# Per-group column table re-laid with the side half delayed by one or two groups, and the column loads of both layers reordered around it

A Trainium2 kernel in raw Bass, reviewed for correctness before it was run.

## The reference

~~~python
import numpy as np
import jax
import jax.numpy as jnp
def _softmax(x, axis=-1):
    return jax.nn.softmax(x, axis=axis)
def _gelu(x):
    return jax.nn.gelu(x, approximate=True)
def _silu(x):
    return jax.nn.silu(x)
def _sigmoid(x):
    return jax.nn.sigmoid(x)
def _layernorm(x, axis=-1, eps=1e-05):
    m = jnp.mean(x, axis=axis, keepdims=True)
    v = jnp.var(x, axis=axis, keepdims=True)
    return (x - m) / jnp.sqrt(v + eps)
def _scatter_add(tgt, idx, src, axis=0):
    return tgt.at[idx].add(src)
def _segment_sum(src, seg, n):
    return jax.ops.segment_sum(src, seg, n)
kernel_name = 'mk_gnn_resnorm_d2_gnn_r8_f874ca'
def setup_inputs(seed: int=0):
    np.random.seed(seed)
    _w = jnp.asarray
    def _rec_inputs():
        import jax
        import jax.numpy as jnp
        _gk = jax.random.key(seed)
        x = -0.000202 + 1 * jax.random.normal(jax.random.fold_in(_gk, 1), (12500, 128), jnp.float32)
        src = jax.random.randint(jax.random.fold_in(_gk, 2), (200000,), 0, 12500, jnp.int32)
        dst = jax.random.randint(jax.random.fold_in(_gk, 3), (200000,), 0, 12500, jnp.int32)
        _o = jnp.argsort(dst, stable=True)
        src = src[_o]
        dst = dst[_o]
        edge_attr_64 = 0.000167468 + 1.0002 * jax.random.normal(jax.random.fold_in(_gk, 11), (200000, 64), jnp.float32)
        return (x, src, dst, edge_attr_64)
    x, src, dst, edge_attr_64 = _rec_inputs()
    def _L0_gnn_setup():
        import jax, jax.numpy as jnp
        import numpy as np
        N_NODES = 6250
        N_EDGES = 100000
        D_IN = 128
        D_OUT = 128
        key = jax.random.key(seed)
        ks = jax.random.split(key, 6)
        x = jax.random.normal(ks[0], (N_NODES, D_IN), dtype=jnp.float32)
        edge_index = jax.random.randint(ks[1], (2, N_EDGES), 0, N_NODES, dtype=jnp.int32)
        s1 = 1.0 / np.sqrt(2 * D_IN)
        s2 = 1.0 / np.sqrt(D_IN)
        W1 = jax.random.normal(ks[2], (2 * D_IN, D_IN), dtype=jnp.float32) * s1
        b1 = jnp.zeros((D_IN,), dtype=jnp.float32)
        W2 = jax.random.normal(ks[3], (D_IN, 1), dtype=jnp.float32) * s2
        b2 = jnp.zeros((1,), dtype=jnp.float32)
        Wl = jax.random.normal(ks[4], (D_IN, D_OUT), dtype=jnp.float32) * s2
        bl = jnp.zeros((D_OUT,), dtype=jnp.float32)
        return {'x': x, 'edge_index': edge_index, 'W1': W1, 'b1': b1, 'W2': W2, 'b2': b2, 'Wl': Wl, 'bl': bl}
    _L0_gnn_all = _L0_gnn_setup()
    _L0_gnn_in = {k: v for k, v in _L0_gnn_all.items() if k in ('W1', 'b1', 'W2', 'b2', 'Wl', 'bl')}
    del _L0_gnn_all
    def _L1_gnn_setup():
        import jax, jax.numpy as jnp
        import numpy as np
        N = 5000
        E = 80000
        ND = 128
        ED = 64
        LN_EPS = 1e-05
        key = jax.random.key(seed)
        ks = jax.random.split(key, 16)
        s = lambda k, shape, fan_in: jax.random.normal(k, shape, dtype=jnp.float32) * (1.0 / np.sqrt(fan_in))
        return {'node_features': jax.random.normal(ks[0], (N, ND), dtype=jnp.float32), 'edge_indices': jax.random.randint(ks[1], (2, E), 0, N, dtype=jnp.int32), 'edge_features': jax.random.normal(ks[2], (E, ED), dtype=jnp.float32), 'W1': s(ks[3], (2 * ND + ED, ND), 2 * ND + ED), 'b1': jnp.zeros((ND,), jnp.float32), 'ln_g': jnp.ones((ND,), jnp.float32), 'ln_b': jnp.zeros((ND,), jnp.float32), 'W2': s(ks[4], (ND, ND), ND), 'b2': jnp.zeros((ND,), jnp.float32), 'gate_w': s(ks[5], (ED, 1), ED), 'gate_b': jnp.zeros((1,), jnp.float32), 'W_ih': s(ks[6], (3 * ND, ND), ND), 'b_ih': jnp.zeros((3 * ND,), jnp.float32), 'W_hh': s(ks[7], (3 * ND, ND), ND), 'b_hh': jnp.zeros((3 * ND,), jnp.float32)}
    _L1_gnn_all = _L1_gnn_setup()
    _L1_gnn_in = {k: v for k, v in _L1_gnn_all.items() if k in ('W1', 'b1', 'ln_g', 'ln_b', 'W2', 'b2', 'gate_w', 'gate_b', 'W_ih', 'b_ih', 'W_hh', 'b_hh')}
    del _L1_gnn_all
    return {'x': x, 'src': src, 'dst': dst, 'edge_attr_64': edge_attr_64, 'L0_gnn_W1': _L0_gnn_in['W1'], 'L0_gnn_b1': _L0_gnn_in['b1'], 'L0_gnn_W2': _L0_gnn_in['W2'], 'L0_gnn_b2': _L0_gnn_in['b2'], 'L0_gnn_Wl': _L0_gnn_in['Wl'], 'L0_gnn_bl': _L0_gnn_in['bl'], 'L1_gnn_W1': _L1_gnn_in['W1'], 'L1_gnn_b1': _L1_gnn_in['b1'], 'L1_gnn_ln_g': _L1_gnn_in['ln_g'], 'L1_gnn_ln_b': _L1_gnn_in['ln_b'], 'L1_gnn_W2': _L1_gnn_in['W2'], 'L1_gnn_b2': _L1_gnn_in['b2'], 'L1_gnn_gate_w': _L1_gnn_in['gate_w'], 'L1_gnn_gate_b': _L1_gnn_in['gate_b'], 'L1_gnn_W_ih': _L1_gnn_in['W_ih'], 'L1_gnn_b_ih': _L1_gnn_in['b_ih'], 'L1_gnn_W_hh': _L1_gnn_in['W_hh'], 'L1_gnn_b_hh': _L1_gnn_in['b_hh']}
def reference(x, src, dst, edge_attr_64, L0_gnn_W1, L0_gnn_b1, L0_gnn_W2, L0_gnn_b2, L0_gnn_Wl, L0_gnn_bl, L1_gnn_W1, L1_gnn_b1, L1_gnn_ln_g, L1_gnn_ln_b, L1_gnn_W2, L1_gnn_b2, L1_gnn_gate_w, L1_gnn_gate_b, L1_gnn_W_ih, L1_gnn_b_ih, L1_gnn_W_hh, L1_gnn_b_hh):
    import jax
    import jax.numpy as jnp
    def _L0_gnn_ref(x, edge_index, W1, b1, W2, b2, Wl, bl):
        import jax, jax.numpy as jnp
        import numpy as np
        N_NODES = 6250
        N_EDGES = 100000
        D_IN = 128
        D_OUT = 128
        row, col = (edge_index[0], edge_index[1])
        n, d = x.shape
        xc = x[row]
        xn = x[col]
        h = jax.nn.relu(xc @ W1[:d] + xn @ W1[d:] + b1)
        mask = jax.nn.sigmoid(h @ W2 + b2)[:, 0]
        seg_sum = jax.ops.segment_sum(mask, row, num_segments=n)
        w = mask / (seg_sum[row] + 1e-09)
        agg = jax.ops.segment_sum(w[:, None] * xn, row, num_segments=n)
        deg = jax.ops.segment_sum(jnp.ones_like(mask), row, num_segments=n)
        out_emb = jnp.where((deg > 0)[:, None], 0.5 * x + 0.5 * agg, x)
        return jax.nn.relu(out_emb @ Wl + bl)
    def _L1_gnn_ref(node_features, edge_indices, edge_features, W1, b1, ln_g, ln_b, W2, b2, gate_w, gate_b, W_ih, b_ih, W_hh, b_hh):
        import jax, jax.numpy as jnp
        import numpy as np
        N = 5000
        E = 80000
        ND = 128
        ED = 64
        LN_EPS = 1e-05
        src, dst = (edge_indices[0], edge_indices[1])
        edge_inputs = jnp.concatenate([node_features[src], node_features[dst], edge_features], axis=1)
        h = edge_inputs @ W1 + b1
        mu = jnp.mean(h, axis=-1, keepdims=True)
        var = jnp.var(h, axis=-1, keepdims=True)
        h = (h - mu) * jax.lax.rsqrt(var + LN_EPS) * ln_g + ln_b
        h = jax.nn.relu(h)
        messages = h @ W2 + b2
        gate = jax.nn.sigmoid(edge_features @ gate_w + gate_b)
        messages = messages * gate
        agg = jax.ops.segment_sum(messages, dst, num_segments=node_features.shape[0])
        gi = agg @ W_ih.T + b_ih
        gh = node_features @ W_hh.T + b_hh
        i_r, i_z, i_n = jnp.split(gi, 3, axis=1)
        h_r, h_z, h_n = jnp.split(gh, 3, axis=1)
        r = jax.nn.sigmoid(i_r + h_r)
        z = jax.nn.sigmoid(i_z + h_z)
        n = jnp.tanh(i_n + r * h_n)
        return (1.0 - z) * n + z * node_features
    edge_index = jnp.stack([src, dst])
    x = _layernorm(x + _L0_gnn_ref(x, edge_index, L0_gnn_W1, L0_gnn_b1, L0_gnn_W2, L0_gnn_b2, L0_gnn_Wl, L0_gnn_bl), axis=-1)
    x = _layernorm(x + _L1_gnn_ref(x, edge_index, edge_attr_64, L1_gnn_W1, L1_gnn_b1, L1_gnn_ln_g, L1_gnn_ln_b, L1_gnn_W2, L1_gnn_b2, L1_gnn_gate_w, L1_gnn_gate_b, L1_gnn_W_ih, L1_gnn_b_ih, L1_gnn_W_hh, L1_gnn_b_hh), axis=-1)
    return x
_drawn_inputs = setup_inputs
def setup_inputs(seed=0):
    import zlib
    import numpy as np
    out = dict(_drawn_inputs(seed))
    spreads = {'L0_gnn_b1': (0.0, 0.8),
     'L0_gnn_bl': (0.0, 0.1),
     'L1_gnn_b1': (0.0, 0.1),
     'L1_gnn_ln_g': (1.0, 0.2),
     'L1_gnn_ln_b': (0.0, 0.1),
     'L1_gnn_b2': (0.0, 0.1),
     'L1_gnn_b_ih': (0.0, 0.521),
     'L1_gnn_b_hh': (0.0, 0.641)}
    factors = {}
    for name, (base, spread) in spreads.items():
        noise = np.random.default_rng([zlib.crc32(name.encode()), seed]).standard_normal(out[name].shape)
        drawn = base * np.exp(spread * noise) if base else spread * noise
        out[name] = jnp.asarray(drawn.astype(out[name].dtype))
    for name, factor in factors.items():
        out[name] = (out[name] * factor).astype(out[name].dtype)
    return out
~~~

## The kernel before

This version passed the check below.

Parts that the change does not touch are left out, as marked.

~~~python
from contextlib import ExitStack, contextmanager
import concourse.bass as bass
from concourse import mybir
from concourse.alu_op_type import AluOpType as ALU
ACT = mybir.ActivationFunctionType
F32 = mybir.dt.float32
BF16 = mybir.dt.bfloat16
I32 = mybir.dt.int32
I16 = mybir.dt.int16
P = 128
N = 12500
E = 200000
D = 128
DE = 64
TILES = -(-N // P)
LASTROWS = N - (TILES - 1) * P
CHUNKS = -(-E // P)
BLOCKS = -(-(CHUNKS + TILES - 1) // P)
STEPS = BLOCKS * P
G = 8
R = 4
GROUPS = STEPS // G
BODIES = GROUPS // R
ROW = 2048
KEYROWS = ROW
EP = 125
EC = E // EP
BASE = 1 << 28
LOW = (1 << 14) - 1
PAD = BASE | (LOW << 14)
# ... lines 31 to 37 left out
def part_semaphores(nc):
    held = []
    def sem(name):
        held.append(nc.alloc_semaphore(name))
# ... lines 42 to 85 left out
def weights_work(nc, s, ins, ctx, turn):
    sb = lambda name, shape, dt: ctx.enter_context(nc.sbuf_tensor(name, shape, dt))
# ... lines 88 to 179 left out
QUARTER = ROW // 4
# ... lines 181 to 270 left out
def prepare_stage(nc, s, ins):
    with ExitStack() as ctx:
        sb = lambda name, shape, dt: ctx.enter_context(nc.sbuf_tensor(name, shape, dt))
# ... lines 274 to 284 left out
        turn = ctx.enter_context(nc.psum_tensor("turn", [P, 16, P], F32))
        xtp = ctx.enter_context(nc.psum_tensor("xtp", [P, 2, 4, P], F32))
        abp = ctx.enter_context(nc.psum_tensor("abp", [P, 2, 2, 2 * D], F32))
# ... lines 288 to 297 left out
        NG = TILES // 2
# ... lines 299 to 440 left out
def regroup_stage(nc, s, ins):
    with ExitStack() as ctx:
        sb = lambda name, shape, dt: ctx.enter_context(nc.sbuf_tensor(name, shape, dt))
# ... lines 444 to 448 left out
        turn = ctx.enter_context(nc.psum_tensor("turn_again", [P, 16, P], F32))
        count = ctx.enter_context(nc.psum_tensor("falls_counted", [P, 512], F32))
# ... lines 451 to 455 left out
        done, left = sorted_at()
        def unsorted(engine, kind):
            engine.wait_ge(flag_made, 1)
            return load_values(nc, kind, s.unsorted[0:1, 0:1], 1)[0]
        with nc.Block() as block:
            @block.sync
            def _(sp):
                with sp.If(unsorted(sp, mybir.EngineType.SP)):
# ... lines 464 to 473 left out
                    with sp.Fori(0, CHUNKS - 1) as c:
# ... lines 475 to 477 left out
                        sp.dma_start(flat[bass.ds(c * P, P), :], key[:, :]).then_inc(moved, 16)
                        sp.dma_start(s.grouped_features[bass.ds(c * P, P), :], features[:, :]).then_inc(moved, 16)
                        sp.wait_ge(moved, c * 32 + 32)
                        sp.sem_inc(go_sp, 1)
                    sp.dma_start(edge[:, :], s.order[E - P:E, :]).then_inc(edge_in, 16)
                    sp.wait_ge(fetched, CHUNKS * 32)
                    sp.dma_start(flat[CHUNKS * P - 64:CHUNKS * P, :], key[64:P, :]).then_inc(moved, 16)
                    sp.dma_start(s.grouped_features[E - P:E, :], features[:, :]).then_inc(moved, 16)
                    sp.wait_ge(moved, CHUNKS * 32)
            @block.gpsimd
# ... lines 488 to 500 left out
            def _(pe):
                nc.tensor.matmul(count[0:1, 0:1], s.falls[:, :], s.sign[:, 0:1],
                                 start=True, stop=True).then_inc(counted, 1)
                with pe.If(unsorted(pe, mybir.EngineType.PE)):
                    sort_on_tensor(nc, pe, keys, turn, s.ident_f, sort_dve, sort_turn, sort_evac, lambda level: None)
# ... lines 506 to 534 left out
def schedule_stage(nc, s):
    LAYERS = (0, 1)
    OFFSET = 2048
    with ExitStack() as ctx:
        def sb(name, shape, dt):
            return [ctx.enter_context(nc.sbuf_tensor(f"{name}_{l}", shape, dt)) for l in LAYERS]
# ... lines 541 to 550 left out
        ranked, told = sb("ranked", [TILES, TILES], BF16), sb("told", [TILES, 3], BF16)
        past, inside = sb("past", [TILES, STEPS], BF16), sb("inside", [TILES, STEPS], BF16)
        chunk_f, chunk_of = sb("chunk_f", [P, BLOCKS], F32), sb("chunk_of", [P, BLOCKS], I32)
        rows = sb("rows", [P, BLOCKS, P], I32)
        stepkey, side = sb("stepkey", [P, STEPS], F32), sb("side", [P, STEPS], I32)
        tile_i, order_i = sb("tile_i", [BLOCKS, P], I16), sb("order_i", [1, TILES], I16)
        columns = sb("columns_sb", [P, GROUPS, 2, G], I32)
        one = lambda name, shape, dt: ctx.enter_context(nc.sbuf_tensor(name, shape, dt))
        side_rows = one("side_rows", [P, BLOCKS, P], I32)
        edge_i, chunk_x = one("edge_i", [BLOCKS, P], I16), one("chunk_x", [P, BLOCKS], F32)
        tile_x, ne, eq = sb("tile_x", [P, BLOCKS], F32), sb("ne", [BLOCKS, 16, G], F32), sb("eq", [BLOCKS, 16, G], F32)
        by_group, rank_in, mid, mids = (sb(n, [BLOCKS, 16, G], F32) for n in ("by_group", "rank_in", "mid", "mids"))
        second, most = sb("second", [BLOCKS, 16, 1], F32), sb("most", [BLOCKS, 16, 1], F32)
# ... lines 564 to 568 left out
        counted = ctx.enter_context(nc.psum_tensor("counted", [P, 4, 512], F32))
        few = [ctx.enter_context(nc.psum_tensor(f"few_{l}", [P, 512], F32)) for l in LAYERS]
# ... lines 571 to 576 left out
        turned = ctx.enter_context(nc.psum_tensor("keys_turned", [P, 2, 4, P], F32))
# ... lines 578 to 590 left out
        with nc.Block() as block:
            @block.sync
            def _(sp):
# ... lines 594 to 603 left out
                    sp.wait_ge(sides[l], 11)
                    sp.dma_start(s.place_in_bank[l].rearrange("a (b n) -> (a b) n", b=BLOCKS),
                                 place_in_bank[l].rearrange("b g k -> b (g k)")).then_inc(stored[l], 16)
                    sp.dma_start(s.few_tiles[l].rearrange("a (b n) -> (a b) n", b=BLOCKS),
                                 few_tiles[l].rearrange("b g k -> b (g k)")).then_inc(stored[l], 16)
                def columns_out(l):
                    sp.wait_ge(made[l], 2 * len(quads))
                    sp.dma_start(s.columns[l][:, :, :, :], columns[l][:, :, :, :]).then_inc(stored[l], 16)
                    sp.wait_ge(rows_made[l], 2 * len(quads))
                    sp.dma_start(s.place_rows[l].rearrange("(b p) e -> p b e", p=P),
                                 place_rows[l][:, :, :]).then_inc(stored[l], 16)
                order_out(0)
                tiles_out(0)
# ... lines 617 to 625 left out
            def _(pool):
                for l, keys in enumerate((s.keys0, s.keys1)):
                    pool.wait_ge(chunk_made[l], 1)
                    for b in range(BLOCKS):
                        pool.indirect_dma_start(
                            out=rows[l][:, b, :], out_offset=None, in_=keys[:, :],
                            in_offset=bass.IndirectOffsetOnAxis(ap=chunk_of[l][:, b:b + 1], axis=0),
                        ).then_inc(rows_in[l][b // 4], 16)
            @block.tensor
            def _(pe):
# ... lines 636 to 648 left out
                def list_steps(l):
# ... lines 650 to 654 left out
                    nc.tensor.matmul(order_ps[l], told[l][:, 0:1], ranked[l][:, :],
                                     start=True, stop=True).then_inc(listed_up[l], 1)
                def turn_tiles(l):
                    pe.wait_ge(tile_copied[l], 1)
                    if l == 1:
                        pe.wait_ge(chunk_copied, 1)
                        nc.tensor.transpose(chunk_turned, chunk_x[:, :], s.ident_f[:, :]).then_inc(chunk_up, 1)
                    nc.tensor.transpose(tile_turned[l], tile_x[l][:, :], s.ident_f[:, :]).then_inc(tile_up[l], 1)
                def count_steps(l):
                    if l:
                        pe.wait_ge(made[0], 2 * len(quads))
                    for b, w in enumerate(widths):
                        last = nc.tensor.matmul(counted[:, b, 0:w], tile_sq[0:TILES, :],
                                                inside[l][:, b * 512:b * 512 + w], start=True, stop=True)
                    last.then_inc(counted_up[l], 1)
                def turn_keys(l, quad):
                    b, e = quads[quad]
                    n = l * len(quads) + quad
                    pe.wait_ge(rows_in[l][quad], 16 * (e - b))
                    if n >= 2:
                        pe.wait_ge(evac, n - 1)
# ... lines 676 to 696 left out
            def _(dve):
                dve.tensor_copy(tile_sq[:, :], s.part_f[:, :]).then_inc(setup, 1)
                dve.memset(ones_sq[:, :], 1.0)
                dve.tensor_scalar(is_last[:, :], s.part_f[0:TILES, 0:1], float(TILES - 1), float(1 << 20),
                                  ALU.is_equal, ALU.mult).then_inc(setup, 1)
                for l in LAYERS:
                    dve.memset(ended[l][:, :, 0:1], 0.0)
                dve.wait_ge(setup, 2)
                dve.tensor_tensor(part_big[:, :], is_last[:, :], s.part_f[0:TILES, 0:1], ALU.add).then_inc(setup, 1)
                def end_tiles(l):
                    dve.wait_ge(last_in[l], 16)
                    dve.tensor_scalar(ends_i[l][:, :], lastkey[l][:, :], 21, 127,
                                      ALU.logical_shift_right, ALU.bitwise_and).then_inc(chain[l], 1)
                    dve.wait_ge(chain[l], 1)
# ... lines 711 to 805 left out
                def split_keys(l, quad):
# ... lines 807 to 812 left out
                    if l == 1:
                        dve.wait_ge(rows_made[0], 2 * len(quads))
                    dve.tensor_scalar(side_rows[:, b:e, :], rows[l][:, b:e, :], 14, LOW,
                                      ALU.logical_shift_right, ALU.bitwise_and).then_inc(rows_made[l], 1)
# ... lines 817 to 819 left out
                    dve.tensor_scalar(columns[l][:, groups, 0, :],
                                      stepkey[l].bitcast(I32)[:, cut].rearrange("p (g k) -> p g k", k=G), LOW, None,
                                      ALU.bitwise_and).then_inc(made[l], 1)
                    dve.wait_ge(rows_made[l], 2 * quad + 1)
                    tile = by_block[l][:, b:e, 0:1].to_broadcast([P, e - b, P])
                    dve.scalar_tensor_tensor(place_rows[l][:, b:e, :], tile, -float(P), side_rows[:, b:e, :],
                                             ALU.mult, ALU.add).then_inc(rows_made[l], 1)
                    dve.wait_ge(sided[l], quad + 1)
                    dve.wait_ge(counted_up[l], 1)
                    dve.scalar_tensor_tensor(
                        columns[l].bitcast(F32)[:, groups, 1, :],
                        counted[:, quad, 0:(e - b) * P].rearrange("p (g k) -> p g k", k=G), -float(P),
                        side[l][:, cut].rearrange("p (g k) -> p g k", k=G), ALU.mult, ALU.add).then_inc(made[l], 1)
                end_tiles(0)
                size_tiles(0)
                rank_tiles(0)
                list_chunks(0)
# ... lines 837 to 851 left out
PAIRS = TILES // 2
START0, START1 = 19, 18
FILL = 9
THREE, TWO = 40, 76
assert THREE % R == 0 and THREE * G > 3 * TILES and TWO % R == 0 and TWO * G > 6 * (TILES - 1)
assert TILES % 2 == 0
def loop_slots(engine, steps, nodes, last):
    def body(o, most=0):
        for q in range(R):
            steps(o * R + q, q, o, most=most)
            nodes(o * R + q, q, o)
    body(0)
    with engine.Fori(1, 4) as o:
        for q in range(R):
            steps(o * R + q, q, o, early=True)
    for o in range(4, THREE // R + 2):
        body(o)
    with engine.Fori(THREE // R + 2, TWO // R) as o:
        body(o, 3)
# ... lines 871 to 888 left out
def later(i, n):
    return not isinstance(i, int) or i >= n
def has(g, back):
    return not isinstance(g, int) or 0 <= g - back < GROUPS
def used(g, n):
    return not isinstance(g, int) or g >= n
def layer0_stage(nc, s, ins):
    W = D + 1
    LAST = START0 + 4 * (PAIRS - 1) + 15
    with ExitStack() as ctx:
        sb = lambda name, shape, dt: ctx.enter_context(nc.sbuf_tensor(name, shape, dt))
        ps = lambda name, shape, dt: ctx.enter_context(nc.psum_tensor(name, shape, dt))
# ... lines 901 to 951 left out
        x1T_made, x1T_evac, cd_made, c_made, near_made = (
            sem("x1T_made"), sem("x1T_evac"), sem("cd_made"), sem("c_made"), sem("near_made"))
        def tile_pair(engine, i):
            if isinstance(i, int) and i == PAIRS - 1:
                return load_values(nc, engine, tile_order[0:1, 2 * i:2 * i + 1], TILES - 2) + (TILES - 1,)
            return load_values(nc, engine, tile_order[0:1, bass.ds(i * 2, 2)], TILES - 2)
        with nc.Block() as block:
            @block.sync
            def _(sp):
                def load_cols(g, q):
                    sp.dma_start(cols[q][:, :, :].rearrange("p a k -> p (a k)"),
                                 s.columns[0].rearrange("p g a k -> p (g a k)")[:, bass.ds(g * (2 * G), 2 * G)]
                                 ).then_inc(cols_in[q], 16)
                def load_spread(g, q):
                    row = s.place_rows[0].rearrange("s e -> (s e)").rearrange("(a n) -> a n", a=1)
                    sp.dma_start(spread[q][:, :], row[:, bass.ds(g * (G * P), G * P)].to_broadcast([P, G * P])
# ... lines 968 to 972 left out
                def load_x(i, there, done, padded):
                    tiles = tile_pair(mybir.EngineType.SP, i)
                    for t in range(2):
# ... lines 976 to 979 left out
                        sp.dma_start(there[rows, t, :], rows_of(ins["x"], tiles[t], last_one)).then_inc(done, 16)
                def store_tiles(i, table, made, done):
                    tiles = tile_pair(mybir.EngineType.SP, i)
                    for t in range(2):
                        tile = tiles[t] * P
                        there = table[tile:tile + P, :] if isinstance(tile, int) else table[bass.ds(tile, P), :]
                        sp.dma_start(there, made[:, t, :]).then_inc(done, 16)
                for q in range(R):
                    load_cols(q, q)
# ... lines 989 to 1017 left out
                sp.dma_start(next1.whh[:, :], s.whh[:, :]).then_inc(next1.w_in, 16)
                sp.dma_start(next1.bias[:, :], s.row_parts[:, 4 * D:8 * D]).then_inc(next1.w_in, 16)
                sp.dma_start(next1.fold_row[:, :],
                             s.plain_rows[:, 2 * D:6 * D].to_broadcast([P, 4 * D])).then_inc(next1.w_in, 16)
                sp.wait_ge(steps_in, 64)
                def steps(g, q, o, early=False, most=0):
                    if not has(g, 0) or not used(g, R):
                        return
                    sp.wait_ge(hotT_made, (o - 1) * R + q + 1)
                    sp.sem_inc(sp_go, 1)
                    load_spread(g, q)
                    sp.wait_ge(hotw_made, (o - 1) * (2 * R) + 2 * q + 2)
                    sp.sem_inc(sp_go, 1)
                    sp.wait_ge(rows_in[q], o * (16 * G))
                    sp.sem_inc(sp_go, 1)
                    load_cols(g, q)
                def nodes(g, q, o):
                    i = pair_at(START0, q, o, 2)
                    if i is not None:
                        if later(i, 1):
                            sp.wait_ge(mixed_made, i)
                            sp.sem_inc(sp_go, 1)
# ... lines 1040 to 1066 left out
            def _(pool):
                for q in range(R):
                    nc.gpsimd.memset(bx[q][:, :, 2 * D:2 * D + 1], 1.0).then_inc(zeroed, 1)
                def gather(q):
                    for k in range(G):
                        pool.indirect_dma_start(
                            out=bx[q][:, k, 0:2 * D], out_offset=None, in_=s.bx[:, :],
                            in_offset=bass.IndirectOffsetOnAxis(ap=cols[q][:, 0, k:k + 1], axis=0),
                        ).then_inc(rows_in[q], 16)
                for q in range(R):
                    pool.wait_ge(cols_in[q], 16)
                    gather(q)
                with pool.Fori(1, BODIES) as o:
                    for q in range(R):
                        pool.wait_ge(cols_in[q], o * 16 + 16)
                        pool.wait_ge(scattered, (o - 1) * (3 * R) + 3 * q + 3)
                        pool.sem_inc(issue, 1)
# ... lines 1084 to 1089 left out
            def _(pe):
                pe.wait_ge(zeroed, R + 1)
                pe.wait_ge(steps_in, 64)
                pe.wait_ge(w_in, 64)
                def steps(g, q, o, early=False, most=0):
                    if has(g, 0):
                        par = q % 2
# ... lines 1097 to 1100 left out
                    if has(g, 0):
                        pe.wait_ge(hotT_made, g + 1)
                        for half in range(2):
                            if used(g, 1):
# ... lines 1105 to 1109 left out
                    if folds:
                        v = (q - 1) % R
                        pe.wait_ge(added, max(g - 2, THREE) * G if isinstance(g, int) else g * G - 2 * G)
                        for k in range(G):
                            if k % 4 == 0:
                                pe.wait_ge(hotw_made, g * 2 + k // 4 - 1)
                            there = out[:, v % 2, 0:W] if k == 0 else out[:, v % 2, bass.ds(places[k], W)]
                            last = nc.tensor.matmul(there, hotw[v % 2][:, k, :], bx[v][:, k, D:D + W],
                                                    start=(k == 0), stop=(k == G - 1))
                        last.then_inc(scattered, 3)
                    elif has(g, 1):
                        v = (q - 1) % R
                        for k in range(G):
                            bank, at = slot[k]
                            if k % 4 == 0:
                                pe.wait_ge(hotw_made, g * 2 + k // 4 - 1)
                            if used(g, 2) and at == 0:
                                pe.wait_ge(added, (g - 2) * G + min(k + 3, G))
# ... lines 1128 to 1164 left out
            def _(act):
# ... lines 1166 to 1168 left out
                def steps(g, q, o, early=False, most=0):
                    par, other = q % 2, 1 - q % 2
                    if has(g, 0):
                        act.wait_ge(spread_in[q], o * 16 + 16)
                        if used(g, 1):
                            act.wait_ge(hotT_made, g)
                        act.sem_inc(act_go, 1)
                        nc.scalar.activation(off[:, :], spread[q][:, :], ACT.Square,
# ... lines 1177 to 1181 left out
                        nc.scalar.activation(hotT[par][:, :], off[:, :], ACT.Relu, bias=s.one[:, 0:1],
                                             scale=-1.0).then_inc(hotT_made, 1)
                    if has(g, 1):
                        act.wait_ge(dotted, g)
# ... lines 1186 to 1191 left out
                        if used(g, 3):
                            act.wait_ge(hotw_made, g * 2 - 4)
                        act.sem_inc(act_go, 1)
                        nc.scalar.activation(mask[:, other, :], sig[:, other, :], ACT.Identity,
# ... lines 1196 to 1241 left out
            def _(dve):
# ... lines 1243 to 1252 left out
                def steps(g, q, o, early=False, most=0):
                    par, other = q % 2, 1 - q % 2
                    v = (q - 1) % R
                    if has(g, 1):
                        dve.wait_ge(rows_in[v], o * (16 * G) + (0 if q == 0 else 16 * G))
                        if used(g, 2):
                            dve.wait_ge(dotted, g - 1)
# ... lines 1260 to 1280 left out
                            there = acc[:, bass.ds(tile, 1), 0:W]
                            dve.tensor_tensor(there, there, out[:, q % 2:q % 2 + 1, place:place + W],
                                              ALU.add).then_inc(added, G // 2 if folds == 2 else 2 if place == W else 3)
                    elif adds:
                        tiles = load_values(nc, mybir.EngineType.DVE, tile_of[0:1, bass.ds((g - 2) * G, G)], TILES - 1)
                    if has(g, 1):
                        dve.wait_ge(mask_made, g)
                    for k in range(G):
                        if adds:
                            bank, at = slot[k]
                            if at == 0:
                                dve.wait_ge(scattered, g * 3 + bank - 5)
                            if used(g, 3) or k:
                                dve.wait_ge(added, g * G - 2 * G + k)
                            there = acc[:, bass.ds(tiles[k], 1), 0:W]
                            dve.tensor_tensor(there, there, out[:, bank:bank + 1, at:at + W],
                                              ALU.add).then_inc(added, 1)
                        if has(g, 1):
                            last = dve.scalar_tensor_tensor(hotw[other][:, k, :], lane,
                                                            cols[v].bitcast(F32)[:, 1, k:k + 1],
                                                            mask[:, other, k:k + 1].to_broadcast([P, P]),
                                                            ALU.is_equal, ALU.mult)
                            if k % 4 == 3:
                                last.then_inc(hotw_made, 1)
                def nodes(g, q, o):
                    i = pair_at(START0, q, o, 5)
# ... lines 1307 to 1365 left out
                    if i is not None:
                        tiles = tile_pair(mybir.EngineType.DVE, i)
                        dve.wait_ge(added, min(g - 1, GROUPS) * G if isinstance(g, int) else g * G - G)
                        if later(i, 1):
                            dve.wait_ge(scaled_made, i)
# ... lines 1371 to 1387 left out
def layer1_early(nc, late):
    early = Shared()
    sb = lambda name, shape, dt: late.enter_context(nc.sbuf_tensor(name, shape, dt))
    sem = lambda name: late.enter_context(nc.semaphore(name))
# ... lines 1392 to 1400 left out
def layer1_stage(nc, s, ins, result):
    W = D + 1
    LAST = START1 + 4 * (PAIRS - 1) + 17
    with ExitStack() as ctx:
        sb = lambda name, shape, dt: ctx.enter_context(nc.sbuf_tensor(name, shape, dt))
        ps = lambda name, shape, dt: ctx.enter_context(nc.psum_tensor(name, shape, dt))
# ... lines 1407 to 1461 left out
        kept_made, y_made, stats_up, var_up, g_ln_made, g_rstd_made, o_made = (
            sem("kept_made"), sem("gy_made"), sem("g_stats"), sem("g_var"), sem("g_ln_made"), sem("g_rstd_made"),
            sem("o_made"))
        def one_tile(engine, i, t):
            if isinstance(i, int) and i == PAIRS - 1 and t == 1:
                return TILES - 1
# ... lines 1468 to 1475 left out
        with nc.Block() as block:
            @block.sync
            def _(sp):
                def load_cols(g, q):
                    sp.dma_start(cols[q][:, :, :].rearrange("p a k -> p (a k)"),
                                 s.columns[1].rearrange("p g a k -> p (g a k)")[:, bass.ds(g * (2 * G), 2 * G)]
                                 ).then_inc(cols_in[q], 16)
                def load_spread(g, q):
                    row = s.place_rows[1].rearrange("s e -> (s e)").rearrange("(a n) -> a n", a=1)
                    sp.dma_start(spread[q % 2][:, :], row[:, bass.ds(g * (G * P), G * P)].to_broadcast([P, G * P])
# ... lines 1486 to 1490 left out
                sp.wait_ge(steps_in, 80)
                def load_features(g, q, features):
                    edges = load_values(nc, mybir.EngineType.SP, edge_of[0:1, bass.ds(g * G, G)], (E - P) // 64)
                    for k in range(G):
                        sp.dma_start(ef[q][:, k, :],
                                     features[bass.ds(edges[k] * 64, P), :]).then_inc(ef_in[q], 16)
                def rows_at(table, tile):
                    return table[tile * P:tile * P + P, :] if isinstance(tile, int) else table[bass.ds(tile * P, P), :]
# ... lines 1499 to 1525 left out
                def load_all(features):
                    for q in range(R):
                        load_features(q, q, features)
                    for q in range(2, R):
                        sp.wait_ge(hotT_made, q - 1)
                        load_spread(q, q)
                    def steps(g, q, o, early=False, most=0):
                        if not has(g, 0) or not used(g, R):
                            return
                        sp.wait_ge(ef_turned, (o - 1) * R + q + 1)
                        sp.sem_inc(sp_go, 1)
                        load_features(g, q, features)
                        sp.wait_ge(hotT_made, (o - 1) * R + q + 3)
                        sp.sem_inc(sp_go, 1)
                        load_spread(g, q)
                        sp.wait_ge(hotw_made, (o - 1) * (2 * R) + 2 * q + 2)
                        sp.sem_inc(sp_go, 1)
                        sp.wait_ge(rows_in[q], o * (16 * G))
                        sp.sem_inc(sp_go, 1)
                        load_cols(g, q)
                    loop_slots(sp, steps, nodes, LAST)
                regrouped = load_values(nc, mybir.EngineType.SP, s.unsorted[0:1, 0:1], 1)[0]
                with sp.If(regrouped):
                    load_all(s.grouped_features)
                with sp.Else():
                    load_all(ins["edge_attr_64"])
                sp.wait_ge(o_out, 32 * PAIRS)
            @block.gpsimd
            def _(pool):
# ... lines 1555 to 1558 left out
                def gather(q):
                    for k in range(G):
                        pool.indirect_dma_start(
                            out=crows[q][:, k, 0:D], out_offset=None, in_=s.c[:, :],
                            in_offset=bass.IndirectOffsetOnAxis(ap=cols[q][:, 0, k:k + 1], axis=0),
                        ).then_inc(rows_in[q], 16)
                for q in range(R):
                    pool.wait_ge(cols_in[q], 16)
                    gather(q)
                with pool.Fori(1, BODIES) as o:
                    for q in range(R):
                        pool.wait_ge(cols_in[q], o * 16 + 16)
                        pool.wait_ge(pre_used, (o - 1) * (3 * R) + 3 * q + 3)
                        pool.sem_inc(issue, 1)
                        gather(q)
            @block.tensor
            def _(pe):
# ... lines 1576 to 1579 left out
                def turn_sums(q, o):
                    i, t = tile_at(START1, q, o, 2)
                    if i is not None:
                        pe.wait_ge(sums_made, i * 2 + t + 1)
                        pe.wait_ge(efT_made, min(o * R + q + 1, GROUPS) if isinstance(o, int) else o * R + q + 1)
                        nc.tensor.transpose(efT_ps[:, 0, :], sums[t][:, :], s.ident_f[:, :]).then_inc(T_made, 1)
                def steps(g, q, o, early=False, most=0):
                    if has(g, 0):
                        pe.wait_ge(ef_in[q], o * (16 * G) + 16 * G)
# ... lines 1589 to 1593 left out
                        for k in range(G // 2):
                            last = nc.tensor.transpose(efT_ps[:, k, :],
                                                       ef[q][:, 2 * k:2 * k + 2, :].rearrange("p a d -> p (a d)"),
                                                       s.ident_f[:, :])
                        last.then_inc(ef_turned, 1)
                    if has(g, 1):
                        par = (q - 1) % 2
                        tiles = load_values(nc, mybir.EngineType.PE, tile_of[0:1, bass.ds((g - 1) * G, G)], TILES - 1)
                        pe.wait_ge(efT_made, g)
                        pe.wait_ge(hotT_made, g)
                        for b, (first, end) in enumerate(thirds):
                            if used(g, 2):
# ... lines 1606 to 1618 left out
                    if folds:
                        par = (q - 3) % 2
                        pe.wait_ge(added, max(g - 4, THREE) * G + 1 if isinstance(g, int) else g * G - 4 * G + 1)
                        for k in range(G):
                            if k % 4 == 0:
                                pe.wait_ge(hotw_made, g * 2 - 5 + k // 4)
                                pe.wait_ge(z_made, g * 2 - 5 + k // 4)
                            there = out[:, par, 0:W] if k == 0 else out[:, par, bass.ds(places[k], W)]
# ... lines 1627 to 1629 left out
                    elif has(g, 3):
                        par = (q - 3) % 2
                        for k in range(G):
                            if k % 4 == 0:
                                pe.wait_ge(hotw_made, g * 2 - 5 + k // 4)
                                pe.wait_ge(z_made, g * 2 - 5 + k // 4)
                            bank, at = slot[k]
# ... lines 1637 to 1642 left out
                def nodes(g, q, o):
                    i, t = tile_at(START1, q, o, 3)
                    if i is not None:
# ... lines 1646 to 1652 left out
                        nc.tensor.matmul(gru[:, 0:3 * D], aggT[t][:, :], wfold[:, :],
                                         start=False, stop=True).then_inc(gru_made, 1)
                loop_slots(pe, steps, nodes, LAST)
            @block.scalar
            def _(act):
# ... lines 1658 to 1711 left out
                def nodes(g, q, o):
                    i, t = tile_at(START1, q, o, 1)
                    if i is not None:
                        tile = one_tile(mybir.EngineType.Activation, i, t)
                        act.wait_ge(added, min(g - 3, GROUPS) * G + 1 if isinstance(g, int) else g * G - 3 * G + 1)
                        if later(i, 1):
                            act.wait_ge(T_made, i * 2 + t - 1)
# ... lines 1719 to 1752 left out
            def _(dve):
# ... lines 1754 to 1766 left out
                def steps(g, q, o, early=False, most=0):
# ... lines 1768 to 1776 left out
                    if has(g, 1):
                        p1 = (q - 1) % R
                        dve.wait_ge(rows_in[p1], o * (16 * G) + (0 if q == 0 else 16 * G))
                        if used(g, 3):
                            dve.wait_ge(scaled, g * 2 - 4)
# ... lines 1782 to 1811 left out
                        if has(g, 2) and k % 4 == 3:
                            half = k // 4
                            dve.wait_ge(scaled, g * 2 + half - 3)
                            part = z[par][:, 4 * half:4 * half + 4, 0:D]
                            dve.tensor_tensor(part, part, floor, ALU.max).then_inc(z_made, 1)
                    if has(g, 2):
                        v = (q - 2) % R
                        dve.wait_ge(gates_made, g - 1)
                        for k in range(G):
                            last = dve.scalar_tensor_tensor(hotw[par][:, k, :], lane,
                                                            cols[v].bitcast(F32)[:, 1, k:k + 1],
                                                            gate[:, par, k:k + 1].to_broadcast([P, P]),
                                                            ALU.is_equal, ALU.mult)
                            if k % 4 == 3:
                                last.then_inc(hotw_made, 1)
                    if folds:
                        dve.wait_ge(scattered, (g - 2) * 3)
# ... lines 1829 to 1833 left out
                    if has(g, 1):
                        dve.wait_ge(gate_read, g)
                        if used(g, 3):
                            dve.wait_ge(hotw_made, g * 2 - 4)
                        dve.tensor_scalar(eg1[:, other, :], eg[:, other, :], 1.0, None, ALU.add).then_inc(eg1_made, 1)
                        dve.wait_ge(eg1_made, g)
# ... lines 1840 to 1901 left out
_INS = ['x', 'src', 'dst', 'edge_attr_64', 'L0_gnn_W1', 'L0_gnn_b1', 'L0_gnn_W2', 'L0_gnn_b2', 'L0_gnn_Wl',
        'L0_gnn_bl', 'L1_gnn_W1', 'L1_gnn_b1', 'L1_gnn_ln_g', 'L1_gnn_ln_b', 'L1_gnn_W2', 'L1_gnn_b2',
        'L1_gnn_gate_w', 'L1_gnn_gate_b', 'L1_gnn_W_ih', 'L1_gnn_b_ih', 'L1_gnn_W_hh', 'L1_gnn_b_hh']
def program(nc, ins, out):
    with ExitStack() as ctx:
        s = Shared()
        sb = lambda name, shape, dt: ctx.enter_context(nc.sbuf_tensor(name, shape, dt))
        sem = lambda name: ctx.enter_context(nc.semaphore(name))
        s.lane, s.minus_part, s.one = sb("lane", [P, P], F32), sb("minus_part", [P, 1], F32), sb("one", [P, 1], F32)
        s.ident_b, s.ident_f = sb("ident_b", [P, P], BF16), sb("ident_f", [P, P], F32)
        s.ones_f = sb("ones_f", [1, P], F32)
        s.tile_of = [nc.dram_tensor(f"tile_of{l}", (1, STEPS), I16).ap() for l in range(2)]
        s.place_in_bank = [nc.dram_tensor(f"place_in_bank{l}", (1, STEPS), I16).ap() for l in range(2)]
        s.few_tiles = [nc.dram_tensor(f"few_tiles_row{l}", (1, 3 * GROUPS), I16).ap() for l in range(2)]
        s.tile_order = [nc.dram_tensor(f"tile_order{l}", (1, TILES), I16).ap() for l in range(2)]
        s.edge_of = nc.dram_tensor("edge_of", (1, STEPS), I16).ap()
        s.columns = [nc.dram_tensor(f"columns{l}", (P, GROUPS, 2, G), I32).ap() for l in range(2)]
        s.place_rows = [nc.dram_tensor(f"place_rows{l}", (STEPS, P), BF16).ap() for l in range(2)]
        s.const_i, s.const_f = sem("const_i"), sem("const_f")
        s.keys0 = nc.dram_tensor("keys0", (KEYROWS, P), I32).ap()
        s.keys1 = nc.dram_tensor("keys1", (STEPS, P), I32).ap()
        s.falls, s.unsorted = sb("falls", [P, 1], F32), sb("unsorted", [1, 1], I32)
        s.edge_key = nc.dram_tensor("edge_key", (E, 1), I32).ap()
        s.order = nc.dram_tensor("order", (KEYROWS * P, 1), I32).ap()
        s.grouped_features = nc.dram_tensor("grouped_features", (E, DE), F32).ap()
        s.bx = nc.dram_tensor("bx", (N, 2 * D), F32).ap()
        s.x1 = nc.dram_tensor("x1", (TILES * P, D), F32).ap()
        s.x1T = nc.dram_tensor("x1_turned", (TILES * P, P), F32).ap()
        s.c = nc.dram_tensor("c", (TILES * P, D), F32).ap()
        s.near = sb("near", [P, TILES, D], F32)
        s.w1cd, s.w1e = sb("w1cd", [P, 2 * D], F32), sb("w1e", [DE, D], F32)
        s.wfold, s.whh = (nc.dram_tensor(n, (P, 3 * D), F32).ap() for n in ("wfold", "whhT"))
        s.row_parts = nc.dram_tensor("row_parts_table", (3, 10 * D), BF16).ap()
        s.plain_rows = nc.dram_tensor("plain_rows", (1, 6 * D), F32).ap()
        with ExitStack() as early:
            s.sem = early.enter_context(part_semaphores(nc))
            brief = lambda name, shape, dt: early.enter_context(nc.sbuf_tensor(name, shape, dt))
# ... lines 1939 to 1944 left out
            s.step_i = early.enter_context(nc.sbuf_tensor("step_i", [P, STEPS], I32))
            s.step_f = early.enter_context(nc.sbuf_tensor("step_f", [P, STEPS], F32))
# ... lines 1947 to 1950 left out
        with ExitStack() as late:
            s.acc = late.enter_context(nc.sbuf_tensor("acc", [P, TILES + 2, D + 1], F32))
            s.layer1 = layer1_early(nc, late)
            with part_semaphores(nc) as s.sem:
                layer0_stage(nc, s, ins)
            s.sem = lambda name: late.enter_context(nc.semaphore(name))
            layer1_stage(nc, s, ins, out)
def kernel(**inputs):
# ... lines 1959 to 1964 left out
    for name in _INS:
        a = _np.ascontiguousarray(inputs[name])
        arrays[f"in_{name}"] = a
        args[name] = nc.dram_tensor(f"in_{name}", a.shape, _mybir.dt.from_np(a.dtype), kind="ExternalInput").ap()
    out = nc.dram_tensor("out_0", (N, D), _mybir.dt.float32, kind="ExternalOutput").ap()
# ... lines 1970 to 1973 left out
~~~

## The change

Each group's column record holds gather indices, needed first, and side values, needed one group later in layer 0 and two later in layer 1. The change stores the side half one or two records further on, so a slot can be reloaded as soon as its gather is done and a much older one-hot product has been built. SP then issues the column load first in each step, which lets the gather start earlier. The table grows by two records, and trip 1 of the slot loop is unrolled so that the first reloads can skip a wait that has no producer yet.

~~~diff
--- before.py
+++ after.py
@@ -553,9 +553,9 @@
         chunk_f, chunk_of = sb("chunk_f", [P, BLOCKS], F32), sb("chunk_of", [P, BLOCKS], I32)
         rows = sb("rows", [P, BLOCKS, P], I32)
         stepkey, side = sb("stepkey", [P, STEPS], F32), sb("side", [P, STEPS], I32)
         tile_i, order_i = sb("tile_i", [BLOCKS, P], I16), sb("order_i", [1, TILES], I16)
-        columns = sb("columns_sb", [P, GROUPS, 2, G], I32)
+        columns = sb("columns_sb", [P, GROUPS + 2, 2, G], I32)
         one = lambda name, shape, dt: ctx.enter_context(nc.sbuf_tensor(name, shape, dt))
         side_rows = one("side_rows", [P, BLOCKS, P], I32)
         edge_i, chunk_x = one("edge_i", [BLOCKS, P], I16), one("chunk_x", [P, BLOCKS], F32)
         tile_x, ne, eq = sb("tile_x", [P, BLOCKS], F32), sb("ne", [BLOCKS, 16, G], F32), sb("eq", [BLOCKS, 16, G], F32)
@@ -606,9 +606,9 @@
                                  place_in_bank[l].rearrange("b g k -> b (g k)")).then_inc(stored[l], 16)
                     sp.dma_start(s.few_tiles[l].rearrange("a (b n) -> (a b) n", b=BLOCKS),
                                  few_tiles[l].rearrange("b g k -> b (g k)")).then_inc(stored[l], 16)
                 def columns_out(l):
-                    sp.wait_ge(made[l], 2 * len(quads))
+                    sp.wait_ge(made[l], 2 * len(quads) + 1)
                     sp.dma_start(s.columns[l][:, :, :, :], columns[l][:, :, :, :]).then_inc(stored[l], 16)
                     sp.wait_ge(rows_made[l], 2 * len(quads))
                     sp.dma_start(s.place_rows[l].rearrange("(b p) e -> p b e", p=P),
                                  place_rows[l][:, :, :]).then_inc(stored[l], 16)
@@ -661,9 +661,9 @@
                         nc.tensor.transpose(chunk_turned, chunk_x[:, :], s.ident_f[:, :]).then_inc(chunk_up, 1)
                     nc.tensor.transpose(tile_turned[l], tile_x[l][:, :], s.ident_f[:, :]).then_inc(tile_up[l], 1)
                 def count_steps(l):
                     if l:
-                        pe.wait_ge(made[0], 2 * len(quads))
+                        pe.wait_ge(made[0], 2 * len(quads) + 1)
                     for b, w in enumerate(widths):
                         last = nc.tensor.matmul(counted[:, b, 0:w], tile_sq[0:TILES, :],
                                                 inside[l][:, b * 512:b * 512 + w], start=True, stop=True)
                     last.then_inc(counted_up[l], 1)
@@ -700,8 +700,10 @@
                 dve.tensor_scalar(is_last[:, :], s.part_f[0:TILES, 0:1], float(TILES - 1), float(1 << 20),
                                   ALU.is_equal, ALU.mult).then_inc(setup, 1)
                 for l in LAYERS:
                     dve.memset(ended[l][:, :, 0:1], 0.0)
+                    dve.memset(columns[l][:, 0:2, 1, :], 0)
+                    dve.memset(columns[l][:, GROUPS:GROUPS + 2, 0, :], 0).then_inc(made[l], 1)
                 dve.wait_ge(setup, 2)
                 dve.tensor_tensor(part_big[:, :], is_last[:, :], s.part_f[0:TILES, 0:1], ALU.add).then_inc(setup, 1)
                 def end_tiles(l):
                     dve.wait_ge(last_in[l], 16)
@@ -825,10 +827,12 @@
                     dve.scalar_tensor_tensor(place_rows[l][:, b:e, :], tile, -float(P), side_rows[:, b:e, :],
                                              ALU.mult, ALU.add).then_inc(rows_made[l], 1)
                     dve.wait_ge(sided[l], quad + 1)
                     dve.wait_ge(counted_up[l], 1)
+                    dve.wait_ge(made[l], 1)
+                    behind = slice(groups.start + 1 + l, groups.stop + 1 + l)
                     dve.scalar_tensor_tensor(
-                        columns[l].bitcast(F32)[:, groups, 1, :],
+                        columns[l].bitcast(F32)[:, behind, 1, :],
                         counted[:, quad, 0:(e - b) * P].rearrange("p (g k) -> p g k", k=G), -float(P),
                         side[l][:, cut].rearrange("p (g k) -> p g k", k=G), ALU.mult, ALU.add).then_inc(made[l], 1)
                 end_tiles(0)
                 size_tiles(0)
@@ -860,9 +864,11 @@
         for q in range(R):
             steps(o * R + q, q, o, most=most)
             nodes(o * R + q, q, o)
     body(0)
-    with engine.Fori(1, 4) as o:
+    for q in range(R):
+        steps(R + q, q, 1, early=True)
+    with engine.Fori(2, 4) as o:
         for q in range(R):
             steps(o * R + q, q, o, early=True)
     for o in range(4, THREE // R + 2):
         body(o)
@@ -1020,18 +1026,19 @@
                 sp.dma_start(next1.fold_row[:, :],
                              s.plain_rows[:, 2 * D:6 * D].to_broadcast([P, 4 * D])).then_inc(next1.w_in, 16)
                 sp.wait_ge(steps_in, 64)
                 def steps(g, q, o, early=False, most=0):
-                    if not has(g, 0) or not used(g, R):
-                        return
-                    sp.wait_ge(hotT_made, (o - 1) * R + q + 1)
-                    sp.sem_inc(sp_go, 1)
-                    load_spread(g, q)
-                    sp.wait_ge(hotw_made, (o - 1) * (2 * R) + 2 * q + 2)
-                    sp.sem_inc(sp_go, 1)
-                    sp.wait_ge(rows_in[q], o * (16 * G))
-                    sp.sem_inc(sp_go, 1)
-                    load_cols(g, q)
+                    if used(g, R) and (has(g, 0) or has(g, 1)):
+                        sp.wait_ge(rows_in[q], o * (16 * G))
+                        sp.sem_inc(sp_go, 1)
+                        if used(g, R + 1):
+                            sp.wait_ge(hotw_made, (o - 1) * (2 * R) + 2 * q)
+                            sp.sem_inc(sp_go, 1)
+                        load_cols(g, q)
+                    if used(g, R) and has(g, 0):
+                        sp.wait_ge(hotT_made, (o - 1) * R + q + 1)
+                        sp.sem_inc(sp_go, 1)
+                        load_spread(g, q)
                 def nodes(g, q, o):
                     i = pair_at(START0, q, o, 2)
                     if i is not None:
                         if later(i, 1):
@@ -1283,8 +1290,9 @@
                                               ALU.add).then_inc(added, G // 2 if folds == 2 else 2 if place == W else 3)
                     elif adds:
                         tiles = load_values(nc, mybir.EngineType.DVE, tile_of[0:1, bass.ds((g - 2) * G, G)], TILES - 1)
                     if has(g, 1):
+                        dve.wait_ge(cols_in[q], o * 16 + 16)
                         dve.wait_ge(mask_made, g)
                     for k in range(G):
                         if adds:
                             bank, at = slot[k]
@@ -1296,9 +1304,9 @@
                             dve.tensor_tensor(there, there, out[:, bank:bank + 1, at:at + W],
                                               ALU.add).then_inc(added, 1)
                         if has(g, 1):
                             last = dve.scalar_tensor_tensor(hotw[other][:, k, :], lane,
-                                                            cols[v].bitcast(F32)[:, 1, k:k + 1],
+                                                            cols[q].bitcast(F32)[:, 1, k:k + 1],
                                                             mask[:, other, k:k + 1].to_broadcast([P, P]),
                                                             ALU.is_equal, ALU.mult)
                             if k % 4 == 3:
                                 last.then_inc(hotw_made, 1)
@@ -1529,21 +1537,22 @@
                     for q in range(2, R):
                         sp.wait_ge(hotT_made, q - 1)
                         load_spread(q, q)
                     def steps(g, q, o, early=False, most=0):
-                        if not has(g, 0) or not used(g, R):
-                            return
-                        sp.wait_ge(ef_turned, (o - 1) * R + q + 1)
-                        sp.sem_inc(sp_go, 1)
-                        load_features(g, q, features)
-                        sp.wait_ge(hotT_made, (o - 1) * R + q + 3)
-                        sp.sem_inc(sp_go, 1)
-                        load_spread(g, q)
-                        sp.wait_ge(hotw_made, (o - 1) * (2 * R) + 2 * q + 2)
-                        sp.sem_inc(sp_go, 1)
-                        sp.wait_ge(rows_in[q], o * (16 * G))
-                        sp.sem_inc(sp_go, 1)
-                        load_cols(g, q)
+                        if used(g, R) and (has(g, 0) or has(g, 2)):
+                            sp.wait_ge(rows_in[q], o * (16 * G))
+                            sp.sem_inc(sp_go, 1)
+                            if used(g, R + 2):
+                                sp.wait_ge(hotw_made, (o - 1) * (2 * R) + 2 * q - 2)
+                                sp.sem_inc(sp_go, 1)
+                            load_cols(g, q)
+                        if used(g, R) and has(g, 0):
+                            sp.wait_ge(ef_turned, (o - 1) * R + q + 1)
+                            sp.sem_inc(sp_go, 1)
+                            load_features(g, q, features)
+                            sp.wait_ge(hotT_made, (o - 1) * R + q + 3)
+                            sp.sem_inc(sp_go, 1)
+                            load_spread(g, q)
                     loop_slots(sp, steps, nodes, LAST)
                 regrouped = load_values(nc, mybir.EngineType.SP, s.unsorted[0:1, 0:1], 1)[0]
                 with sp.If(regrouped):
                     load_all(s.grouped_features)
@@ -1814,13 +1823,13 @@
                             dve.wait_ge(scaled, g * 2 + half - 3)
                             part = z[par][:, 4 * half:4 * half + 4, 0:D]
                             dve.tensor_tensor(part, part, floor, ALU.max).then_inc(z_made, 1)
                     if has(g, 2):
-                        v = (q - 2) % R
+                        dve.wait_ge(cols_in[q], o * 16 + 16)
                         dve.wait_ge(gates_made, g - 1)
                         for k in range(G):
                             last = dve.scalar_tensor_tensor(hotw[par][:, k, :], lane,
-                                                            cols[v].bitcast(F32)[:, 1, k:k + 1],
+                                                            cols[q].bitcast(F32)[:, 1, k:k + 1],
                                                             gate[:, par, k:k + 1].to_broadcast([P, P]),
                                                             ALU.is_equal, ALU.mult)
                             if k % 4 == 3:
                                 last.then_inc(hotw_made, 1)
@@ -1914,9 +1923,9 @@
         s.place_in_bank = [nc.dram_tensor(f"place_in_bank{l}", (1, STEPS), I16).ap() for l in range(2)]
         s.few_tiles = [nc.dram_tensor(f"few_tiles_row{l}", (1, 3 * GROUPS), I16).ap() for l in range(2)]
         s.tile_order = [nc.dram_tensor(f"tile_order{l}", (1, TILES), I16).ap() for l in range(2)]
         s.edge_of = nc.dram_tensor("edge_of", (1, STEPS), I16).ap()
-        s.columns = [nc.dram_tensor(f"columns{l}", (P, GROUPS, 2, G), I32).ap() for l in range(2)]
+        s.columns = [nc.dram_tensor(f"columns{l}", (P, GROUPS + 2, 2, G), I32).ap() for l in range(2)]
         s.place_rows = [nc.dram_tensor(f"place_rows{l}", (STEPS, P), BF16).ap() for l in range(2)]
         s.const_i, s.const_f = sem("const_i"), sem("const_f")
         s.keys0 = nc.dram_tensor("keys0", (KEYROWS, P), I32).ap()
         s.keys1 = nc.dram_tensor("keys1", (STEPS, P), I32).ap()
~~~

## The check

The check is the build for the chip, then a run in the instruction-level simulator with its race detector on. The run must end, and the outputs must be finite and agree with the reference within bounds. The ways it can end:

A. it passes
B. a data race: two accesses to the same memory (SBUF, PSUM or DRAM) that nothing orders, a PSUM bank conflict among them
C. a semaphore race: a wait that different increments can meet, or an increment or clear that is not ordered with a wait and can change what the wait sees
D. deadlock or hang: instructions wait on each other for ever, whether the build finds the cycle, the simulator stops, or the run times out
E. NaN or inf turns up in an output or on the way
F. wrong values: finite, but they differ from the reference by more than the check allows
G. a read of memory that was never written or still holds another tile's data, or an access out of bounds
H. the build refuses the kernel: no space, an operand or instruction that the hardware rules do not allow, or a check of the builder such as low-precision accumulation
I. the chip stops the program with an error

## The review, before the run

Numbers: TILES 98, CHUNKS 1563, BLOCKS 13, STEPS 1664, GROUPS 208, BODIES 52. `quads` is taken as four entries (13 blocks by four). The table has 210 records.

**Table layout.** The index half is written at records 0..207. The side half goes to `behind`, which is 1..208 for l=0 and 2..209 for l=1. In layer 0, DVE step g builds the product of group g-1 from `cols[q]`, loaded from record g, which holds side(g-1). In layer 1 it builds g-2 from record g, which holds side(g-2). Both agree.

**Uninitialised bytes (least trusted place).** The memsets cover side 0:2 and index 208:210 in both layers. For l=0, side record 209 is written by nobody, yet `sp.dma_start(s.columns[l][:, :, :, :], columns[l][:, :, :, :])` copies it to DRAM. Layer 0 loads at most record 208 (`has(g, 1)`), so no arithmetic consumes those bytes. They travel as I32, so a NaN fill is only a bit pattern. This fails only if the simulator refuses an unwritten DMA source as such.

**`made`.** One memset increment plus two per quad gives 9. Both `2 * len(quads) + 1` waits ask for 9. All increments come from DVE in order, so `dve.wait_ge(made[l], 1)` can only mean the memsets. It orders the overlap at side record 1 of layer 0. Layer 1 has no overlap.

**Slot reuse, layer 0.** Before load g, slot q holds the indices of g-4 and the side of g-5.
- `rows_in[q] >= o*128` means the gather of body o-1 has finished.
- `hotw_made >= (o-1)*8 + 2q` equals 2(g-4), so groups through g-5 are built.
- g=4 has no earlier side reader, and `used(g, R + 1)` skips the wait.

**Slot reuse, layer 1.** The wait is 2(g-5), so groups through g-6 are built. g=4 and g=5 skip it. g=6 waits for 2, which is group 0, the first reader of slot 2.

**`cols_in`.** DVE now waits for `o * 16 + 16`, the same value Pool uses. The next load of the slot needs a product that DVE builds after this wait, or, where DVE does not read, the gather that Pool issues after its own wait. Two loads never share the semaphore in flight. The Trainium skill's DMA page says only the full 16 means landed, and every wait is a full multiple.

**Tail.** Layer 0 loads record 208 at o=52. It needs `rows_in[0]` 6656 = 52·128, exactly the final count, and `hotw_made` 408. DVE then waits for 848 = 53·16. Layer 1 also loads 209. DVE waits on every extra load, so none is outstanding when semaphores or buffers are released. LAST (226 and 227) covers these steps.

**Deadlock.** DVE step g now needs SP's column load of step g.
- In layer 0 its mask already depended on `load_spread(g)`, because ACT makes hotT(g) first.
- In layer 1 PE transposes features g before the rest of its step, so the dependence on SP step g existed there too.
- The waits moved ahead name gather g-4 and products g-5 or g-6, all made in earlier steps. No cycle forms.
- In the tail the SP node work keeps the same relative position, so it adds no backward edge.

**Unrolled trip 1.** g is 4..7 as integers. The visible `has` and `used` thresholds give what the symbolic path gave, apart from the new R+1 and R+2 tests. `nodes` stays out of this trip. Trips 2 and 3 remain dynamic, with positive wait values.

**Safe, briefly.** SBUF grows by 256 bytes per partition. The visible schedule tensors plus `near` come to about 160 KB, under the roughly 208 KB the skill's SBUF page gives as usable. Index and side writes keep their dtypes and bitcasts. `v` in layer 0 is still defined for `rows_in[v]`. `hotw` reuse is untouched. The gather's indices are protected by the full `rows_in` count.

**Left open.** Omitted lines could hold another `made` wait or another reader of the side half. Nothing visible points to one.

Chances: A 0.74, B 0.05, C 0.03, D 0.05, E 0.01, F 0.02, G 0.07, H 0.02, I 0.01.

Forecast: A

## The result

The version read memory that it had not written, or went out of bounds.

~~~text
RuntimeError: Attempt to read data for sbuf tensor columns_sb_0 (id: 126) accessed memory that's partially uninitialized
~~~

## The repair

A later version passed the same check. Against the failing version:

~~~diff
--- before.py
+++ after.py
@@ -696,19 +696,19 @@
             @block.vector
             def _(dve):
                 dve.tensor_copy(tile_sq[:, :], s.part_f[:, :]).then_inc(setup, 1)
                 dve.memset(ones_sq[:, :], 1.0)
                 dve.tensor_scalar(is_last[:, :], s.part_f[0:TILES, 0:1], float(TILES - 1), float(1 << 20),
                                   ALU.is_equal, ALU.mult).then_inc(setup, 1)
                 for l in LAYERS:
                     dve.memset(ended[l][:, :, 0:1], 0.0)
                     dve.memset(columns[l][:, 0:2, 1, :], 0)
-                    dve.memset(columns[l][:, GROUPS:GROUPS + 2, 0, :], 0).then_inc(made[l], 1)
+                    dve.memset(columns[l][:, GROUPS:GROUPS + 2, :, :], 0).then_inc(made[l], 1)
                 dve.wait_ge(setup, 2)
                 dve.tensor_tensor(part_big[:, :], is_last[:, :], s.part_f[0:TILES, 0:1], ALU.add).then_inc(setup, 1)
                 def end_tiles(l):
                     dve.wait_ge(last_in[l], 16)
                     dve.tensor_scalar(ends_i[l][:, :], lastkey[l][:, :], 21, 127,
                                       ALU.logical_shift_right, ALU.bitwise_and).then_inc(chain[l], 1)
                     dve.wait_ge(chain[l], 1)
                     dve.tensor_scalar(ends[l][:, :], ends_i[l][:, :], float(TILES - 1), None,
                                       ALU.min).then_inc(chain[l], 1)
~~~

## Why

**The fault.** The change grows the table to `columns = sb("columns_sb", [P, GROUPS + 2, 2, G], I32)`. TILES is 98, CHUNKS 1563, BLOCKS 13, STEPS 1664 and GROUPS 208, so each layer has records 0 to 209, each with an index half and a side half.

Both layers get the same two extra records, but the side shift depends on the layer: `behind = slice(groups.start + 1 + l, groups.stop + 1 + l)`. The writers, taking the quads to cover groups 0 to 207, are:

| Half | Writer | Layer 0 | Layer 1 |
|---|---|---|---|
| index | `tensor_scalar` into `columns[l][:, groups, 0, :]` | 0..207 | 0..207 |
| index | `dve.memset(columns[l][:, GROUPS:GROUPS + 2, 0, :], 0)` | 208, 209 | 208, 209 |
| side | `dve.memset(columns[l][:, 0:2, 1, :], 0)` | 0, 1 | 0, 1 |
| side | `scalar_tensor_tensor` into `behind` | 1..208 | 2..209 |

In layer 1 everything is written. In layer 0 side records 0 to 208 are written and side record 209 is not. That leaves eight int32 values, 32 bytes, in every partition.

**How the message arises.** `columns_out(0)` waits for `made[0]` to reach nine, which it does: one increment from the memsets and eight from the quads. It then runs `sp.dma_start(s.columns[l][:, :, :, :], columns[l][:, :, :, :])`, which reads all 210 records. The source includes the hole, so the simulator reports `columns_sb_0` as "partially uninitialized". The wait was correct. Every write shown carries an increment or precedes one on the same engine, and none of them covered those bytes.

The name and the word "partially" both fit: layer 0 alone has the hole, and only a small part of the tensor is missing. Before the change the table had exactly GROUPS records and no shift, so the two writers filled it and the same whole-tensor copy passed.

**The repair.** It is one line: the second memset becomes `columns[l][:, GROUPS:GROUPS + 2, :, :]`. Side record 209 of layer 0 now holds zero before the copy.

The line also clears side record 208 in layer 0 and side records 208 and 209 in layer 1. Those were never missing, because the last quad writes them afterwards. The existing `dve.wait_ge(made[l], 1)` orders that new overlap, since the increment is still attached to the widened memset. The count stays nine, so no wait had to move.

This removes the unwritten read itself. It does not change any value that the layers use in the code shown. Layer 0 loads column records only while `has(g, 0) or has(g, 1)`, so up to 208, and never loads 209. Storing only the written records would be another way out; not run.

The repair touches nothing else. The reordered SP loads, the unrolled trip, the new `cols_in` waits and the shifted reads of `cols[q]` stand unchanged in the version that passed.

**Not settled.** The message names the tensor, not the instruction. The whole-tensor copy is the one read shown that spans the hole. The definition of `quads` is in lines left out.

## On a chip

Probably no harm: the copy would carry 32 leftover bytes per partition into record 209 of layer 0's DRAM table, and the shown layer 0 loads stop at record 208. This rests on the code; nothing shown says that a chip objects to copying unwritten SBUF.

## The review in hindsight

The review found the exact cause and chose another letter. It wrote "For l=0, side record 209 is written by nobody, yet" the copy takes it to DRAM, and it called this the least trusted place.

What went wrong is the weight given to "This fails only if the simulator refuses an unwritten DMA source as such." The review treated that condition as unlikely, because "no arithmetic consumes those bytes" and they travel as I32. Whether bytes are consumed later, and in which dtype, is a question about values. The refusal is about the read itself, and the full-slice `dma_start` is a read.

No line of code closed this doubt, yet G got 0.07. The code showed the unwritten read in full, and ending G of the check names such a read: the source slice is `[:, :, :, :]`, the table has GROUPS + 2 records for both layers, and the layer 0 shift reaches only `groups.stop + 1`.

The rest held up: its verdicts on slot reuse, `made` counts, the tail and deadlock agree with the later version, which passed with those lines unchanged.

## What to carry to other kernels

When a buffer is padded or its contents are shifted, list the written ranges for each half and each layer and compare their union with every slice that is read, whole-tensor DMA stores included. In this run the simulator refused a read of partly unwritten SBUF, although no shown load used the missing bytes afterwards. Where one padding serves several shifts, work out the smallest shift separately, because it can leave the end of the buffer unwritten. A semaphore count that is met does not show that the writes cover the buffer.
